# A change to a kernel

A Trainium2 kernel in Tile. Each change is traced through the code before it is run; then its result is given, and at the end why.

## The inputs

From the reference program:

~~~python
kernel_name = 'mk_perceiver_d1_seqx_r2_5fee95'
~~~

The reference program's inputs, by name, type and shape:

~~~text
x: float32 [32, 64, 512]
ctx_1024: float32 [32, 1601, 512]
mask_BxS2_bk0: bool [32, 1601]
L0_xattn_rms_scale: float32 [512]
L0_xattn_q_w: float32 [4, 512, 128]
L0_xattn_kv_w: float32 [2, 1, 512, 128]
L0_xattn_out_w: float32 [4, 128, 512]
L0_attn_WQ: float32 [512, 512]
L0_attn_WK: float32 [512, 512]
L0_attn_WV: float32 [512, 512]
L0_attn_WO: float32 [512, 512]
L0_ffn_W_fc: float32 [2048, 512]
L0_ffn_ln_w: float32 [2048]
L0_ffn_ln_b: float32 [2048]
L0_ffn_W_proj: float32 [512, 2048]
~~~

## The kernel

This version passes the check below. Parts that the changes do not touch are left out, as marked.

~~~python
from contextlib import ExitStack
import numpy as np
import concourse.bass as bass
import concourse.tile as tile
from concourse import mybir
from concourse._compat import with_exitstack
from concourse.masks import make_identity
F32 = mybir.dt.float32
I32 = mybir.dt.int32
F32R = mybir.dt.float32r
U8 = mybir.dt.uint8
AF = mybir.ActivationFunctionType
ALU = mybir.AluOpType
AX = mybir.AxisListType
PSUM = bass.MemoryType.PSUM
P = 128
B, T, D = 32, 64, 512
S = 1601
NT = B * T // P
DC = D // P
NH, HD = 4, 128
MASK_FILL = -2.3819763e38
HEADS, DK = 16, 32
CAUSAL_FILL = -3.0e38
FF = 2048
GT = 4
GT = 4
FC = FF // P
# ... lines 29 to 38 stand in the diff
def perceiver_kernel(ctx: ExitStack, tc: tile.TileContext, a: dict, out: bass.AP):
    nc = tc.nc
    x_in = a["x"].rearrange("b t d -> (b t) d")
    out2 = out.rearrange("b t d -> (b t) d")
    mem = a["ctx_1024"]
    const = ctx.enter_context(tc.tile_pool(name="const", bufs=1))
    xpool = ctx.enter_context(tc.tile_pool(name="xres", bufs=1))
    small = ctx.enter_context(tc.tile_pool(name="small", bufs=4))
    norm = ctx.enter_context(tc.tile_pool(name="norm", bufs=2))
    ident = const.tile([P, P], F32, name="ident")
    make_identity(nc, ident)
    ones = const.tile([P, P], F32, name="ones")
    nc.vector.memset(ones, 1.0)
    neghalf = const.tile([P, HEADS], F32, name="neghalf")
    nc.vector.memset(neghalf, -0.5)
    xs = [xpool.tile([P, D], F32, tag=f"x{t}", name=f"x{t}") for t in range(NT)]
    bank = const.tile([P, 4, FF], F32, name="bank")
    attention_weights = {
        k: bank[:, i].rearrange("p (c d) -> p c d", d=D) for i, k in enumerate(("WQ", "WK", "WV", "WO"))
    }
    qT_all = bank.rearrange("p c (s h t) -> p (c s) h t", h=NH, t=T)
    def centred(src, gain, eps, name):
        stats = small.tile([P, 6], F32, tag="stats", name=f"stats_{name}")
        nc.vector.bn_stats(stats, src)
        mv = small.tile([P, 2], F32, tag="mv", name=f"mv_{name}")
        nc.vector.bn_aggr(mv, stats)
        rs = small.tile([P, 1], F32, tag="rs", name=f"rs_{name}")
        nc.vector.tensor_scalar(rs, mv[:, 1:2], gain, eps, ALU.mult, ALU.add)
        nc.gpsimd.tensor_tensor(rs, rs, neghalf[:, 0:1], ALU.pow)
        xn = norm.tile([P, D], F32, tag="xn", name=f"xn_{name}")
        nc.vector.tensor_scalar(xn, src, mv[:, 0:1], rs, ALU.subtract, ALU.mult)
        return xn
    H = HD // 2
    wkv = const.tile([P, DC, 2, HD], F32, name="wkv")
    wo = const.tile([P, NH, D], F32, name="wo")
    turned_probs = wo.rearrange("p h (k q) -> p (h k) q", q=P)
    ints = const.tile([1, B + 1], I32, name="ints")
    with ExitStack() as st:
        q1 = st.enter_context(tc.tile_pool(name="q1", bufs=1))
        q2 = st.enter_context(tc.tile_pool(name="q2", bufs=2))
        q4 = st.enter_context(tc.tile_pool(name="q4", bufs=4))
        qs_t = st.enter_context(tc.tile_pool(name="qs_t", bufs=2, space=PSUM))
        qs_q = st.enter_context(tc.tile_pool(name="qs_q", bufs=4, space=PSUM))
        qs_r = st.enter_context(tc.tile_pool(name="qs_r", bufs=1, space=PSUM))
        wq = q1.tile([P, DC, NH, HD], F32, name="wq")
        scale1 = q1.tile([P, DC], F32, name="scale1")
        qcos = q1.tile([P, T], F32, name="qcos")
# ... lines 86 to 92 stand in the diff
            nc.sync.dma_start(raws[t], x_in[t * P : (t + 1) * P, :])
        nc.scalar.dma_start(scale1, a["rms"])
        fetch(0)
        for h in range(NH):
            (nc.sync if h % 2 else nc.scalar).dma_start(
                wq[:, :, h, :], a["L0_xattn_q_w"][h].rearrange("(c p) h -> p c h", p=P)
            )
        fetch(1)
        nc.scalar.dma_start(m8, a["maskE"])
        nc.sync.dma_start(qcos, a["qcos"])
        nc.sync.dma_start(qsin, a["qsin"])
        nc.scalar.dma_start(table, a["rank"])
        nc.scalar.dma_start(steps, a["steps"])
        fetch(2)
        fetch(3)
# ... lines 108 to 111 left out
        nc.scalar.dma_start(wo, a["L0_xattn_out_w"].rearrange("n h d -> h n d"))
        nc.vector.tensor_scalar(scale1, scale1, 1.0, None, ALU.add)
        def query_input(g):
            xT = q2.tile([P, DC, 2 * P], F32, tag="xT", name=f"xT_{g}")
            for i in range(2):
                t = 2 * g + i
                xn = centred(raws.pop(t), 1.0 + 1e-6, 1e-11, f"q{t}")
                tp = qs_t.tile([P, DC, P], F32, tag="tp", name=f"tpq_{t}")
                for c in range(DC):
                    nc.tensor.transpose(tp[:, c, :], xn[:, c * P : (c + 1) * P], ident)
                nc.scalar.copy(xT[:, :, i * P : (i + 1) * P], tp)
                if t + 4 < NT:
                    fetch(t + 4)
            return xT
        def queries(g, xT):
            for h in range(NH):
                ps = qs_q.tile([P, 4, T], F32, tag="q", name=f"q_{g}_{h}")
                for c in range(DC):
                    nc.tensor.matmul(
                        ps.rearrange("p b t -> p (b t)"),
                        wq[:, c, h, :],
                        xT[:, c, :],
                        start=(c == 0),
                        stop=(c == DC - 1),
                    )
                t = q2.tile([P, 4, T], F32, tag="rt", name=f"rtq_{g}_{h}")
                u = q2.tile([P, 4, T], F32, tag="ru", name=f"ruq_{g}_{h}")
                wide = lambda v: v.unsqueeze(1).to_broadcast([v.shape[0], 4, T])
                nc.vector.tensor_tensor(t[:H], ps[H:], wide(qsin[H:]), ALU.mult)
                nc.vector.tensor_tensor(t[H:], ps[:H], wide(qsin[:H]), ALU.mult)
                nc.vector.tensor_tensor(u, ps, wide(qcos), ALU.mult)
                nc.gpsimd.tensor_tensor(qT_all[:, 4 * g : 4 * g + 4, h, :], u, t, ALU.add)
# ... lines 144 to 158 stand in the diff
            nc.vector.tensor_tensor(own, key, table[:, 1], ALU.mult)
            mine = q1.tile([B, 1], F32, name="mine")
            nc.vector.tensor_reduce(mine, own, AX.X, ALU.add)
            above = q1.tile([B, B], F32, name="above")
            nc.vector.tensor_scalar(above, key, mine, None, ALU.is_gt)
            rank = q1.tile([B, 1], F32, name="rank")
            nc.vector.tensor_reduce(rank, above, AX.X, ALU.add)
            here = q1.tile([B, B], F32, name="here")
            nc.vector.tensor_scalar(here, table[:, 2], rank, None, ALU.is_equal)
            placed = qs_r.tile([P, 2, B], F32, tag="r", name="placed")
            nc.tensor.matmul(placed[:1, 0], mine, here, start=True, stop=True)
            nc.tensor.matmul(placed[:1, 1], table[:, 3, 0:1], here, start=True, stop=True)
            fits = q1.tile([1, 2, B], F32, name="fits")
            nc.vector.tensor_tensor(fits[:, 0], placed[:1, 0], table[:1, 4], ALU.is_lt)
            nc.vector.tensor_scalar(fits[:, 1], placed[:1, 0], float(B), None, ALU.is_ge)
            fit = q1.tile([1, 1], F32, name="fit")
            nc.vector.tensor_reduce(fit, fits.rearrange("p k b -> p (k b)"), AX.X, ALU.min)
# ... lines 176 to 178 left out
        for c in range(DC):
            (nc.gpsimd if c % 2 else nc.vector).tensor_scalar(
                wq[:, c], wq[:, c], scale1[:, c : c + 1], None, ALU.mult
            )
        for g in range(B // 4):
            after = query_input(g + 1) if g + 1 < B // 4 else None
            queries(g, xT)
            if g == 0:
                ranks()
                for c in range(DC):
                    nc.gpsimd.tensor_scalar(
                        wkv[:, c], wkv[:, c], scale1[:, c : c + 1], None, ALU.mult
                    )
            xT = after
    def load_attention_weights():
        for k, w in attention_weights.items():
            nc.sync.dma_start(w, a[f"L0_attn_{k}"].rearrange("(c p) d -> p c d", p=P))
    def sequence(i, engine=mybir.EngineType.SP):
        return nc.values_load(
            ints[:, i : i + 1],
            engines=[engine],
            min_val=0,
            max_val=B - 1,
            skip_runtime_bounds_check_because="a permutation of the sequences, made by ranking them",
        )
    def cross_last():
# ... lines 205 to 398 stand in the diff
        cw = st.enter_context(tc.tile_pool(name="cw", bufs=1))
        ctp = st.enter_context(tc.tile_pool(name="ctp", bufs=3))
        natp = st.enter_context(tc.tile_pool(name="natp", bufs=3))
        lgp = st.enter_context(tc.tile_pool(name="lgp", bufs=10))
        p3 = st.enter_context(tc.tile_pool(name="p3", bufs=3))
        p2 = st.enter_context(tc.tile_pool(name="p2", bufs=2))
        p1 = st.enter_context(tc.tile_pool(name="p1", bufs=1))
        ps_kv = st.enter_context(tc.tile_pool(name="ps_kv", bufs=3, space=PSUM))
        ps_lg = st.enter_context(tc.tile_pool(name="ps_lg", bufs=2, space=PSUM))
        ps_m = st.enter_context(tc.tile_pool(name="ps_m", bufs=2, space=PSUM))
        ps_e = st.enter_context(tc.tile_pool(name="ps_e", bufs=1, space=PSUM))
        H = HD // 2
        cts, nats, msqs, rstds = {}, {}, {}, {}
        kTs, vTs, vs, lgs, mxs, encTs = {}, {}, {}, {}, {}, {}
        def load_wide(b, k):
            s0, w = SPANS[k]
            ct = ctp.tile([P, DC, SPANS[-1][1]], F32, tag="ct", name=f"ct_{b}_{k}")
            src = a["ctxT"][b].rearrange("(c p) s -> p c s", p=P)
            nc.sync.dma_start(ct[:, :, :w], src[:, :, s0 : s0 + w])
            cts[b, k] = ct
        def load_long(b, c0):
            ids = range(c0, min(NC, c0 + 2))
            nat = natp.tile([P, 2, D], F32, tag="nat", name=f"nat_{b}_{c0}")
            if rows(ids[-1]) == P:
                src = mem[b, c0 * P : (ids[-1] + 1) * P, :]
                nc.sync.dma_start(nat, src.rearrange("(c p) d -> p c d", p=P))
            else:
                nc.sync.dma_start(nat[: rows(c0), 0, :], mem[b, c0 * P : S, :])
            nats[b, c0] = nat
        def squares(b, c0):
            if c0 == 0:
                msqs[b] = small.tile([P, NC], F32, tag="msq", name=f"msq_{b}")
                rstds[b] = small.tile([P, NC], F32, tag="rstd", name=f"rstd_{b}")
            nat = nats.pop((b, c0))
            for j, c in enumerate(range(c0, min(NC, c0 + 2))):
                n = rows(c)
                sq = p1.tile([P, D], F32, tag="sq", name=f"sq_{b}_{c}")
                nc.scalar.activation(
                    sq[:n], nat[:n, j, :], AF.Square, accum_out=msqs[b][:n, c : c + 1]
                )
        def inverse_rms(b, c0, c1):
            n = rows(c1 - 1) if c1 - c0 == 1 else P
            m, r = msqs[b][:n, c0:c1], rstds[b][:n, c0:c1]
            nc.vector.tensor_scalar(r, m, 1.0 / D, 1e-6, ALU.mult, ALU.add)
            nc.gpsimd.tensor_tensor(r, r, neghalf[:n, : c1 - c0], ALU.pow)
        load_wide(0, 0)
        kcos = cw.tile([P, S], F32, name="kcos")
        ksin = cw.tile([P, S], F32, name="ksin")
        nc.scalar.dma_start(kcos, a["kcos"])
        nc.scalar.dma_start(ksin, a["ksin"])
# ... lines 449 to 451 left out
        for t in range(NT):
            nc.scalar.dma_start(xs[t], x_in[t * P : (t + 1) * P, :])
        m8 = cw.tile([P, B, NC], U8, name="m8")
        nc.scalar.dma_start(m8, a["maskT"])
        bias = cw.tile([P, B, NC], F32, name="bias")
        nc.gpsimd.tensor_scalar(bias, m8, -1.0, -MASK_FILL, ALU.add, ALU.mult)
        def keys(b, k):
            s0, w = SPANS[k]
            if k == 0:
                kTs[b] = p2.tile([P, S], F32, tag="kT", name=f"kT_{b}")
            ps = ps_kv.tile([P, 512], F32, tag="kv", name=f"pk_{b}_{k}")
            for c in range(DC):
                nc.tensor.matmul(
                    ps[:, :w], wkv[:, c, 0], cts[b, k][:, c, :w], start=(c == 0), stop=(c == DC - 1)
                )
            t = p2.tile([P, SPANS[-1][1]], F32, tag="rt", name=f"rt_{b}_{k}")
            u = p2.tile([P, SPANS[-1][1]], F32, tag="ru", name=f"ru_{b}_{k}")
            at = slice(s0, s0 + w)
# ... lines 470 to 473 left out
        def values(b, k):
            w = SPANS[k][1]
            if k == 0:
                vs[b] = p2.tile([P, NC, HD], F32, tag="v", name=f"v_{b}")
            ct = cts.pop((b, k))
            ps = ps_kv.tile([P, 512], F32, tag="kv", name=f"pv_{b}_{k}")
# ... lines 480 to 486 left out
        def values_turned(b, k):
            vT, v, r = vTs.pop((b, k)), vs[b], rstds[b]
            tp = ps_m.tile([P, 4, HD], F32, tag="mm", name=f"vt_{b}_{k}")
# ... lines 490 to 505 left out
        def logits(b):
            qT = qT_all[:, b].rearrange("p h t -> p (h t)")
            kT, r = kTs.pop(b), rstds.pop(b)
            mx = p2.tile([P, 2, NQ], F32, tag="mx", name=f"mx_{b}")
            lgs[b] = []
            for c0 in range(0, NC, 2):
                ps = ps_lg.tile([P, 2, NQ], F32, tag="lg", name=f"ps_{b}_{c0}")
                lg = lgp.tile([P, 2, NQ], F32, tag="lg", name=f"lg_{b}_{c0}")
                ids = range(c0, min(NC, c0 + 2))
                for j, c in enumerate(ids):
                    n = rows(c)
                    nc.tensor.matmul(
                        ps[:n, j, :], kT[:, c * P : c * P + n], qT, start=True, stop=True
                    )
                for j, c in enumerate(ids):
                    n = rows(c)
                    nc.vector.tensor_scalar(
                        lg[:n, j, :],
                        ps[:n, j, :],
                        r[:n, c : c + 1],
                        bias[:n, b, c : c + 1],
                        ALU.mult,
                        ALU.add,
                    )
                n, m = rows(ids[-1]), len(ids)
                if c0 == 2:
                    nc.vector.tensor_tensor(mx, lgs[b][0], lg, ALU.max)
                elif c0 > 2:
                    nc.vector.tensor_tensor(mx[:n, :m], mx[:n, :m], lg[:n, :m], ALU.max)
                lgs[b].append(lg)
            nc.vector.tensor_tensor(mx[:, 0], mx[:, 0], mx[:, 1], ALU.max)
            mxs[b] = mx
        def exponentials(b):
            mx = mxs.pop(b)
            tp = ps_m.tile([P, 2, P], F32, tag="mm", name=f"mt_{b}")
            for j in range(2):
                nc.tensor.transpose(tp[:, j, :], mx[:, 0, j * P : (j + 1) * P], ident)
            top = small.tile([P, 2], F32, tag="top", name=f"top_{b}")
            nc.vector.tensor_reduce(top, tp, AX.X, ALU.max)
            diag = p1.tile([P, 2, P], F32, tag="diag", name=f"diag_{b}")
            for j in range(2):
                nc.vector.tensor_scalar(diag[:, j, :], ident, top[:, j : j + 1], None, ALU.mult)
            mb = ps_m.tile([P, NQ], F32, tag="mm", name=f"mb_{b}")
            nc.tensor.matmul(mb, ones, diag.rearrange("p j q -> p (j q)"), start=True, stop=True)
            for i, lg in enumerate(lgs[b]):
                m = min(2, NC - 2 * i)
                n = rows(2 * i + m - 1)
                part = lg[:n, :m]
                nc.vector.tensor_tensor(
                    part, part, mb[:n].unsqueeze(1).to_broadcast([n, m, NQ]), ALU.subtract
                )
                nc.scalar.activation(part, part, AF.Exp)
        def attend(b):
            lg, v = lgs.pop(b), vs.pop(b)
            enc = ps_e.tile([P, NQ], F32, tag="enc", name=f"enc_{b}")
            for c in range(NC):
                n = rows(c)
                nc.tensor.matmul(
                    enc, v[:n, c, :], lg[c // 2][:n, c % 2, :], start=(c == 0), stop=(c == NC - 1)
                )
            tot = p2.tile([P, 2, NQ], F32, tag="tot", name=f"tot_{b}")
            nc.gpsimd.tensor_tensor(tot, lg[0], lg[1], ALU.add)
            for i in range(2, len(lg)):
                m = min(2, NC - 2 * i)
                n = rows(2 * i + m - 1)
                nc.gpsimd.tensor_tensor(tot[:n, :m], tot[:n, :m], lg[i][:n, :m], ALU.add)
            nc.gpsimd.tensor_tensor(tot[:, 0], tot[:, 0], tot[:, 1], ALU.add)
            sums = ps_m.tile([P, NQ], F32, tag="mm", name=f"sums_{b}")
            nc.tensor.matmul(sums, ones, tot[:, 0], start=True, stop=True)
            inv = p2.tile([P, NQ], F32, tag="inv", name=f"inv_{b}")
            nc.vector.reciprocal(inv, sums)
            t, s = b // 2, b % 2
            if s == 0:
                encTs[t] = p2.tile([P, NH, P], F32, tag="encT", name=f"encT_{t}")
            nc.vector.tensor_tensor(
                encTs[t][:, :, s * T : (s + 1) * T],
                enc.rearrange("p (h t) -> p h t", h=NH),
                inv.rearrange("p (h t) -> p h t", h=NH),
                ALU.mult,
            )
        def cross_out(t):
            encT = encTs.pop(t)
            o = ps_m.tile([P, D], F32, tag="mm", name=f"xo_{t}")
            for h in range(NH):
                nc.tensor.matmul(
                    o, encT[:, h, :], wo[:, h, :], start=(h == 0), stop=(h == NH - 1)
                )
            nc.vector.tensor_tensor(xs[t], o, xs[t], ALU.add)
# ... lines 594 to 649 left out
            tot = psum.tile([P, D], F32, tag="mm", name=f"abstot_{name}")
# ... lines 651 to 667 left out
    def self_attention(wf, raw):
        st = ExitStack()
        aw = st.enter_context(tc.tile_pool(name="aw", bufs=1))
        p2 = st.enter_context(tc.tile_pool(name="a2", bufs=2))
        ps_m = st.enter_context(tc.tile_pool(name="as_m", bufs=3, space=PSUM))
# ... lines 673 to 693 left out
                tp = ps_m.tile([P, DC, P], F32, tag="mm", name=f"atp_{g}_{t}")
# ... lines 695 to 705 left out
                ps = ps_m.tile([P, GT * P], F32, tag="mm", name=f"a{w}_{g}_{m}")
# ... lines 707 to 718 left out
                ps = ps_m.tile([P, D], F32, tag="mm", name=f"aV_{g}_{i}")
# ... lines 720 to 762 left out
        def mix(g, t, s, V):
            pT = turned_probs
            for m in range(DC):
                tp = ps_m.tile([P, 4, P], F32, tag="mm", name=f"aptp_{g}_{t}_{m}")
                for r in range(4):
                    nc.tensor.transpose(tp[:, r, :], s[:, r, m, :], ident)
                eng = nc.vector.tensor_copy if m % 2 else nc.scalar.copy
# ... lines 770 to 784 left out
        def self_out(g, t, oT):
            ps = ps_m.tile([P, D], F32, tag="mm", name=f"aout_{g}_{t}")
# ... lines 787 to 793 left out
        for _ in heads(0, xT):
# ... lines 795 to 799 left out
        for i in range(NT):
            g, t = i // GT, i % GT
            if t == 0 and g + 1 < NT // GT:
                steps = heads(g + 1, xT)
# ... lines 804 to 821 left out
    def feed_forward(wf, p_ready, p_quarter, store):
        st = ExitStack()
# ... lines 824 to 827 left out
        ps_m = st.enter_context(tc.tile_pool(name="fs_m", bufs=2, space=PSUM))
        ps_t = st.enter_context(tc.tile_pool(name="fs_t", bufs=2, space=PSUM))
# ... lines 830 to 836 left out
        def hidden(t):
            xn = centred(xs[t], 1.0, 1e-5, f"f{t}")
            tp = ps_t.tile([P, DC, P], F32, tag="tp", name=f"ftp_{t}")
# ... lines 840 to 846 left out
            for k in range(4):
                cols = slice(k * D, (k + 1) * D)
                ps = ps_m.tile([P, D], F32, tag="mm", name=f"fh_{t}_{k}")
# ... lines 850 to 867 left out
        def turned(g, c, hs):
            tp = ps_t.tile([P, GT, P], F32, tag="tp", name=f"htp_{g}_{c}")
            for t in range(GT):
                nc.tensor.transpose(tp[:, t, :], hs[t][:, c * P : (c + 1) * P], ident)
            hT = wo[:, c % 4].rearrange("p (t q) -> p t q", q=P)
            nc.scalar.activation(
                hT, tp, AF.Identity, scale=lnw[:, c : c + 1], bias=lnb[:, c : c + 1]
            )
            hi = ft.tile([P, GT, P], F32R, tag="hTh", name=f"hTh_{g}_{c}")
            lo = ft.tile([P, GT, P], F32R, tag="hTl", name=f"hTl_{g}_{c}")
            halves(hi, lo, hT)
# ... lines 879 to 883 left out
        for g in range(NT // GT):
            after = []
            ys = [ps_y.tile([P, D], F32, tag="y", name=f"y_{g}_{t}") for t in range(GT)]
            ahead = [turned(g, 0, hs), turned(g, 1, hs)]
            for c in range(FC):
                if c + 2 < FC:
                    ahead.append(turned(g, c + 2, hs))
                parts = ahead.pop(0)
                for t in range(GT):
                    for i, part in enumerate(parts):
                        nc.tensor.matmul(
                            ys[t],
                            part[:, t, :],
# ... lines 897 to 900 left out
                if c in (0, 4, 8, 11) and g + 1 < NT // GT:
                    after.append(hidden((g + 1) * GT + len(after)))
            for t in range(GT):
                i = g * GT + t
                nc.vector.tensor_tensor(xs[i], ys[t], xs[i], ALU.add)
# ... lines 906 to 908 left out
    fits = nc.values_load(
# ... lines 910 to 912 left out
        skip_runtime_bounds_check_because="the result of a comparison",
# ... lines 914 to 919 left out
    def store_ranked(t):
        for i in (2 * t, 2 * t + 1):
            half = slice(i % 2 * T, i % 2 * T + T)
            put = nc.sync.dma_start(
                out[bass.ds(sequence(i), 1)].rearrange("b t d -> (b t) d"), xs[t][half, :]
            ).ins
            tc.declare_no_dep(put, group="stores", reason="each sequence is stored once, by its rank")
            tc.add_to_no_dep_group("stores", put)
    def store_plain(t):
        nc.sync.dma_start(out2[t * P : (t + 1) * P, :], xs[t])
    with tc.If(fits > 0) as ways:
        cross_last()
        rest(store_ranked)
    with ways.Else():
        cross_all()
        rest(store_plain)
def rotary(positions):
    half = HD // 2
    freq = np.float32(2.0 / HD) * np.arange(half, dtype=np.float32)
    timescale = np.float32(10000.0) ** freq
# ... lines 940 to 947 stand in the diff
    t[:, 1] = np.eye(B)
    t[:, 2] = ORDER
    t[:, 3] = np.arange(B)[:, None]
    t[:, 4] = B * (np.array(CAP) + 1)
    return t
def constants():
    kc, ks = rotary(np.arange(S))
    qc, qs = rotary(S + np.arange(T))
    q, k = np.arange(P)[:, None], np.arange(P)[None, :]
    seen = (q // T == k // T) & (k <= q)
    made = {
        "kcos": kc.T,
        "ksin": ks.T,
# ... lines 961 to 970 stand in the diff
    import concourse.bacc as bacc
    from concourse.bass_utils import run_bass_kernel_spmd
    given = {n: np.asarray(v) for n, v in inputs.items()}
    arrays = {n: given[n] for n in (
        "x", "ctx_1024", "L0_xattn_q_w", "L0_xattn_kv_w", "L0_xattn_out_w",
        "L0_attn_WQ", "L0_attn_WK", "L0_attn_WV", "L0_attn_WO",
    )}
    arrays["ctxT"] = given["ctx_1024"].transpose(0, 2, 1)
    padded = np.pad(given["mask_BxS2_bk0"], ((0, 0), (0, NC * P - S)))
    arrays["maskT"] = padded.reshape(B, NC, P).transpose(2, 0, 1)
    ends = np.pad(given["mask_BxS2_bk0"], ((0, 0), (NC * P - S, 0)))
    arrays["maskE"] = ends.reshape(B, NC, P)[:, ::-1].transpose(2, 0, 1)
    arrays["mask"] = given["mask_BxS2_bk0"]
    arrays["rms"] = given["L0_xattn_rms_scale"].reshape(DC, P).T
    arrays["W_fcT"] = given["L0_ffn_W_fc"].T
    arrays["W_projT"] = given["L0_ffn_W_proj"].T
    arrays["ln_w"] = given["L0_ffn_ln_w"].reshape(FC, P).T
    arrays["ln_b"] = given["L0_ffn_ln_b"].reshape(FC, P).T
    arrays.update(constants())
    arrays = {n: np.ascontiguousarray(v) for n, v in arrays.items()}
    nc = bacc.Bacc("TRN2", target_bir_lowering=False, num_devices=1)
    aps = {
        n: nc.dram_tensor(f"in_{n}_dram", v.shape, mybir.dt.from_np(v.dtype), kind="ExternalInput").ap()
        for n, v in arrays.items()
    }
    out = nc.dram_tensor("out_0_dram", (B, T, D), F32, kind="ExternalOutput").ap()
# ... lines 997 to 1000 left out
~~~

## The check

Each version is built for the chip and then run in the instruction-level simulator with its race detector on. The run must end, and the outputs must be finite and agree with the reference within bounds. A version can fail by a data race, a semaphore race, a deadlock, NaN or inf, wrong values, a read of memory that it has not written, or a refusal by the build. The simulator fills memory that was never written with NaN and refuses most reads of bytes that still belong to an earlier tile. Tile gives a tile its slot at its first write; tiles of one tag take their slots in the order in which the code first writes them, while other ready work may be reordered; a deadlock over slots is found when the kernel is built. The race detector takes semaphore waits and drains, with what follows from them, as order. Queue order serves between TensorE's matmuls and transposes, except in the row-tile case below; on another engine it does not order a compute instruction's write after an earlier compute instruction's read, whatever the distance. It also counts as data races, when nothing orders them, two engines on one PSUM bank and 32-partition quadrant, reads included; two matmuls from different row tiles of one tiling mode into one bank and quadrant; and two Pool instructions in which different Q7 cores both read or both write the same 16 partitions, the cores being counted from each operand's start partition. A wait on an engine's compute instruction covers its earlier compute instructions. Most reads of SBUF or PSUM bytes last written under another tensor's name are refused, padding included.

## Change 1, to the kernel above

~~~diff
--- before.py
+++ after.py
@@ -29,10 +29,24 @@
 NC = -(-S // P)
 NQ = NH * T
 SPANS = [(0, 3 * P), (3 * P, 3 * P), (6 * P, 3 * P), (9 * P, S - 9 * P)]
-CAPS = [4] * 5 + [3] * 14 + [2] * 9 + [1] * 4
-ORDER = [r for pair in zip(range(B // 2), range(B - 1, 0, -1)) for r in pair]
-CAP = [CAPS[r] for r in ORDER]
-WIN = max(CAPS)
+HALVES = [7] * 4 + [6] * 7 + [5] * 6 + [4] * 5 + [3] * 5 + [2] * 4 + [1]
+def paired():
+    order = []
+    for odd in (1, 0):
+        of = [r for r in range(B) if HALVES[r] % 2 == odd]
+        half = len(of) // 2
+        order += [(of[k], of[-1 - k]) for k in range(half)]
+    kinds = [(HALVES[r], HALVES[q]) for r, q in order]
+    turn = [(7, 1), (7, 3), (5, 3), (5, 5), (6, 4), (4, 4), (6, 2)]
+    return [r for kind in turn for pair, k in zip(order, kinds) if k == kind for r in pair]
+ORDER = paired()
+CAP = [HALVES[r] for r in ORDER]
+PAIRS = list(zip(CAP[::2], CAP[1::2]))
+WIN = max(map(sum, PAIRS)) // 2
+WHOLE = [(7, 1), (7, 3), (5, 5), (6, 4), (6, 2)]
+PART = {(5, 3): (7, 3), (4, 4): (6, 4)}
+TABLE = [WHOLE.index(PART.get(k, k)) for k in PAIRS]
+SKIP = [(sum(PART.get(k, k)) - sum(k)) // 2 for k in PAIRS]
 def rows(c):
     return min(P, S - c * P)
 @with_exitstack
@@ -86,7 +100,7 @@
         qsin = q1.tile([P, T], F32, name="qsin")
         m8 = q1.tile([P, B, NC], U8, name="m8")
         table = q1.tile([B, 5, B], F32, name="table")
-        steps = q1.tile([B, NC], F32, name="steps")
+        steps = q1.tile([B, 2, NC], F32, name="steps")
         raws = {}
         def fetch(t):
             raws[t] = q4.tile([P, D], F32, tag="xraw", name=f"xraw_{t}")
@@ -144,15 +158,27 @@
         def ranks():
             mf = q1.tile([P, B, NC], F32, name="mf")
             nc.vector.tensor_copy(mf, m8)
-            count = qs_r.tile([P, B, NC], F32, tag="r", name="count")
-            flat = lambda v: v.rearrange("p b c -> p (b c)")
-            nc.tensor.matmul(flat(count[:B]), ones[:, :B], flat(mf), start=True, stop=True)
-            tiles = q1.tile([B, B, NC], F32, name="tiles")
-            nc.vector.scalar_tensor_tensor(
-                tiles, count[:B], 0.0, steps.unsqueeze(1).to_broadcast([B, B, NC]), ALU.is_gt, ALU.mult
-            )
+            halves = q1.tile([B, B, 2, NC], F32, name="halves")
+            for k in range(2):
+                part = slice(k * T, (k + 1) * T)
+                count = qs_r.tile([P, B, NC], F32, tag="r", name=f"count_{k}")
+                nc.tensor.matmul(
+                    count[:B].rearrange("p b c -> p (b c)"),
+                    ones[part, :B],
+                    mf[part].rearrange("p b c -> p (b c)"),
+                    start=True,
+                    stop=True,
+                )
+                nc.vector.scalar_tensor_tensor(
+                    halves[:, :, k],
+                    count[:B],
+                    0.0,
+                    steps[:, k].unsqueeze(1).to_broadcast([B, B, NC]),
+                    ALU.is_gt,
+                    ALU.mult,
+                )
             need = q1.tile([B, B], F32, name="need")
-            nc.vector.tensor_reduce(need, tiles, AX.X, ALU.max)
+            nc.vector.tensor_reduce(need, halves.rearrange("p b k c -> p b (k c)"), AX.X, ALU.max)
             key = q1.tile([B, B], F32, name="key")
             nc.vector.scalar_tensor_tensor(key, need, float(B), table[:, 0], ALU.mult, ALU.add)
             own = q1.tile([B, B], F32, name="own")
@@ -205,194 +231,254 @@
         st = ExitStack()
         late2 = st.enter_context(tc.tile_pool(name="late2", bufs=2))
         late3 = st.enter_context(tc.tile_pool(name="late3", bufs=3))
-        ctp = st.enter_context(tc.tile_pool(name="ctp", bufs=3))
-        natp = st.enter_context(tc.tile_pool(name="natp", bufs=3))
         p1 = st.enter_context(tc.tile_pool(name="p1", bufs=1))
         p2 = st.enter_context(tc.tile_pool(name="p2", bufs=2))
         p3 = st.enter_context(tc.tile_pool(name="p3", bufs=3))
-        ps_lg = st.enter_context(tc.tile_pool(name="ps_lg", bufs=1, space=PSUM))
+        natp = st.enter_context(tc.tile_pool(name="natp", bufs=6))
+        ps_lg = st.enter_context(tc.tile_pool(name="ps_lg", bufs=2, space=PSUM))
         ps_pt = st.enter_context(tc.tile_pool(name="ps_pt", bufs=2, space=PSUM))
         ps_e = st.enter_context(tc.tile_pool(name="ps_e", bufs=1, space=PSUM))
         ps_m = st.enter_context(tc.tile_pool(name="ps_m", bufs=1, space=PSUM))
         ps_kv = st.enter_context(tc.tile_pool(name="ps_kv", bufs=2, space=PSUM))
-        kcos = p1.tile([P, WIN, HD], F32, name="kcos4")
-        ksin = p1.tile([P, WIN, HD], F32, name="ksin4")
-        cts, nats, m8s, biases, rstds, kns, vs, krs, kTs = {}, {}, {}, {}, {}, {}, {}, {}, {}
-        qss, probs, encTs = {}, {}, {}
-        def load(i):
-            v, c = sequence(i), CAP[i]
-            at = slice(S - c * P, S)
-            ct = ctp.tile([P, DC, WIN * P], F32, tag="ct", name=f"ct_{i}")
-            src = a["ctxT"][bass.ds(v, 1)].rearrange("b (c p) s -> p (b c) s", p=P)
-            nc.sync.dma_start(ct[:, :, : c * P], src[:, :, at])
-            cts[i] = ct
-            for j in range(0, c, 2):
-                n = min(2, c - j)
-                nat = natp.tile([P, 2, D], F32, tag="nat", name=f"nat_{i}_{j}")
-                src = mem[bass.ds(v, 1), S - (c - j) * P : S - (c - j - n) * P, :]
-                nc.sync.dma_start(nat[:, :n], src.rearrange("b (c p) d -> p (b c) d", p=P))
-                nats[i, j] = nat
-            m8s[i] = p3.tile([P, WIN * P], U8, tag="m8", name=f"m8_{i}")
-            nc.sync.dma_start(
-                m8s[i][:, : c * P], a["mask"][bass.ds(v, 1), at].to_broadcast([P, c * P])
-            )
-            t, half = i // 2, slice(i % 2 * T, i % 2 * T + T)
-            nc.sync.dma_start(xs[t][half, :], a["x"][bass.ds(v, 1)].rearrange("b t d -> (b t) d"))
-        def fetch_queries(i):
-            v = sequence(i)
-            qs = late3.tile([P, NQ], F32, tag="qs", name=f"qs_{i}")
-            nc.sync.dma_start(qs, qT_all[:, bass.ds(v, 1)].rearrange("p b h t -> p (b h t)"))
-            qss[i] = qs
-        def squares(i):
-            c = CAP[i]
-            ms = small.tile([P, WIN], F32, tag="ms", name=f"ms_{i}")
-            r = small.tile([P, WIN], F32, tag="rstd", name=f"rstd_{i}")
-            for j in range(c):
-                nat = nats[i, j // 2 * 2]
-                sq = p1.tile([P, D], F32, tag="sq", name=f"sq_{i}_{j}")
-                nc.scalar.activation(
-                    sq, nat[:, j % 2, :], AF.Square, accum_out=ms[:, j : j + 1]
-                )
-            nc.vector.tensor_scalar(r[:, :c], ms[:, :c], 1.0 / D, 1e-6, ALU.mult, ALU.add)
-            nc.gpsimd.tensor_tensor(r[:, :c], r[:, :c], neghalf[:, :c], ALU.pow)
-            rstds[i] = r
-            bias = p3.tile([P, WIN * P], F32, tag="bias", name=f"bias_{i}")
+        N = WIN * P
+        cts, nats, m8s, biases, mss, rstds, kvs, krs, kTs = {}, {}, {}, {}, {}, {}, {}, {}, {}
+        qss, probs, tops, tots, encTs, tabs = {}, {}, {}, {}, {}, {}
+        def tiles(p):
+            return sum(PAIRS[p]) // 2
+        def parts(p):
+            n, m = PAIRS[p]
+            return (0, n * T), (n * T, m * T)
+        def load(p):
+            vals = [sequence(2 * p + s) for s in range(2)]
+            ct = p2.tile([P, DC, N], F32, tag="ct", name=f"ct_{p}")
+            m8 = p3.tile([P, N], U8, tag="m8", name=f"m8_{p}")
+            for j in range(tiles(p)):
+                nats[p, j] = natp.tile([P, D], F32, tag="nat", name=f"nat_{p}_{j}")
+            for s, (v, (at, n)) in enumerate(zip(vals, parts(p))):
+                src = a["ctxT"][bass.ds(v, 1)].rearrange("b (c p) s -> p (b c) s", p=P)
+                nc.sync.dma_start(ct[:, :, at : at + n], src[:, :, S - n :])
+                done = 0
+                while done < n:
+                    j, row = divmod(at + done, P)
+                    w = min(P - row, n - done)
+                    src = mem[bass.ds(v, 1), S - n + done : S - n + done + w, :]
+                    nc.sync.dma_start(
+                        nats[p, j][row : row + w, :], src.rearrange("b s d -> (b s) d")
+                    )
+                    done += w
+                nc.sync.dma_start(
+                    m8[:, at : at + n], a["mask"][bass.ds(v, 1), S - n :].to_broadcast([P, n])
+                )
+                nc.sync.dma_start(
+                    xs[p][s * T : (s + 1) * T, :], a["x"][bass.ds(v, 1)].rearrange("b t d -> (b t) d")
+                )
+            cts[p], m8s[p] = ct, m8
+            kind, tabs[p] = TABLE[p], None
+            if p and kind == TABLE[p - 1]:
+                tabs[p] = tabs[p - 1]
+            else:
+                tabs[p] = p2.tile([P, 2, WIN, HD], F32, tag="tab", name=f"tab_{kind}")
+                nc.sync.dma_start(tabs[p], a["ktables"][kind])
+        def fetch_queries(p):
+            qs = late2.tile([P, 2, NQ], F32, tag="qs", name=f"qs_{p}")
+            for s in range(2):
+                v = sequence(2 * p + s)
+                nc.sync.dma_start(
+                    qs[:, s], qT_all[:, bass.ds(v, 1)].rearrange("p b h t -> p (b h t)")
+                )
+            qss[p] = qs
+        def square(p, j):
+            if j == 0:
+                mss[p] = small.tile([P, WIN], F32, tag="ms", name=f"ms_{p}")
+            sq = p1.tile([P, D], F32, tag="sq", name=f"sq_{p}_{j}")
+            nc.scalar.activation(
+                sq, nats.pop((p, j)), AF.Square, accum_out=mss[p][:, j : j + 1]
+            )
+        def inverse_rms(p):
+            n = tiles(p)
+            r = small.tile([P, WIN], F32, tag="rstd", name=f"rstd_{p}")
+            nc.vector.tensor_scalar(r[:, :n], mss.pop(p)[:, :n], 1.0 / D, 1e-6, ALU.mult, ALU.add)
+            nc.gpsimd.tensor_tensor(r[:, :n], r[:, :n], neghalf[:, :n], ALU.pow)
+            rstds[p] = r
+            bias = p2.tile([P, N], F32, tag="bias", name=f"bias_{p}")
             nc.gpsimd.tensor_scalar(
-                bias[:, : c * P], m8s.pop(i)[:, : c * P], -1.0, -MASK_FILL, ALU.add, ALU.mult
-            )
-            biases[i] = bias
-        def project(i, j):
+                bias[:, : n * P], m8s.pop(p)[:, : n * P], -1.0, -MASK_FILL, ALU.add, ALU.mult
+            )
+            biases[p] = bias
+        def project(p, j):
             if j == 0:
-                kns[i] = p2.tile([P, WIN, HD], F32, tag="kn", name=f"kn_{i}")
-                vs[i] = late3.tile([P, WIN, HD], F32, tag="v", name=f"v_{i}")
-            ps = ps_kv.tile([P, 2, HD], F32, tag="kv", name=f"kv_{i}_{j}")
+                kvs[p] = late3.tile([P, WIN, 2, HD], F32, tag="kv", name=f"kv_{p}")
+            ps = ps_kv.tile([P, 2, HD], F32, tag="kv", name=f"kvp_{p}_{j}")
             for c in range(DC):
                 nc.tensor.matmul(
                     ps.rearrange("p k h -> p (k h)"),
-                    cts[i][:, c, j * P : (j + 1) * P],
+                    cts[p][:, c, j * P : (j + 1) * P],
                     wkv[:, c].rearrange("p k h -> p (k h)"),
                     start=(c == 0),
                     stop=(c == DC - 1),
                 )
-            r = rstds[i][:, j : j + 1]
-            nc.scalar.activation(kns[i][:, j, :], ps[:, 0], AF.Copy, scale=r)
-            nc.scalar.activation(vs[i][:, j, :], ps[:, 1], AF.Copy, scale=r)
-        def rotate(i):
-            c = CAP[i]
-            kn = kns.pop(i)[:, :c]
-            co, si = kcos[:, WIN - c :], ksin[:, WIN - c :]
-            u = p1.tile([P, WIN, HD], F32, tag="ru", name=f"ru_{i}")
-            t = p1.tile([P, WIN, HD], F32, tag="rt", name=f"rt_{i}")
-            kr = p2.tile([P, WIN, HD], F32, tag="kr", name=f"kr_{i}")
-            nc.gpsimd.tensor_tensor(u[:, :c], kn, co, ALU.mult)
-            nc.vector.tensor_tensor(t[:, :c, :H], kn[:, :, H:], si[:, :, H:], ALU.mult)
-            nc.vector.tensor_tensor(t[:, :c, H:], kn[:, :, :H], si[:, :, :H], ALU.mult)
-            nc.gpsimd.tensor_tensor(kr[:, :c], u[:, :c], t[:, :c], ALU.add)
-            krs[i] = kr
-        def turn_keys(i):
-            c, kr = CAP[i], krs.pop(i)
-            tp = ps_m.tile([P, WIN * P], F32, tag="mm", name=f"kt_{i}")
-            for j in range(c):
-                nc.tensor.transpose(tp[:, j * P : (j + 1) * P], kr[:, j, :], ident)
-            kTs[i] = p2.tile([P, WIN * P], F32, tag="kT", name=f"kT_{i}")
-            nc.vector.tensor_copy(kTs[i][:, : c * P], tp[:, : c * P])
-        def logits(i):
-            n, qs, kT, bias = CAP[i] * P, qss.pop(i), kTs.pop(i), biases.pop(i)
-            ps = ps_lg.tile([P, 2, WIN * P], F32, tag="lg", name=f"lgp_{i}")
-            pr = late3.tile([P, 2, WIN * P], F32, tag="pr", name=f"pr_{i}")
+            nc.scalar.activation(kvs[p][:, j], ps, AF.Copy, scale=rstds[p][:, j : j + 1])
+        def rotate(p):
+            n, at = tiles(p), SKIP[p]
+            kn = kvs[p][:, :n, 0]
+            co, si = (tabs[p][:, k, at : at + n] for k in range(2))
+            t = p1.tile([P, WIN, HD], F32, tag="rt", name=f"rt_{p}")
+            kr = p2.tile([P, WIN, HD], F32, tag="kr", name=f"kr_{p}")
+            nc.gpsimd.tensor_tensor(kr[:, :n], kn, co, ALU.mult)
+            nc.vector.tensor_tensor(t[:, :n, :H], kn[:, :, H:], si[:, :, H:], ALU.mult)
+            nc.vector.tensor_tensor(t[:, :n, H:], kn[:, :, :H], si[:, :, :H], ALU.mult)
+            nc.gpsimd.tensor_tensor(kr[:, :n], kr[:, :n], t[:, :n], ALU.add)
+            krs[p] = kr
+        def turn_keys(p):
+            n, kr = tiles(p), krs.pop(p)
+            kT = p2.tile([P, N], F32, tag="kT", name=f"kT_{p}")
+            for j0 in range(0, n, 4):
+                m = min(4, n - j0)
+                tp = ps_m.tile([P, 4 * P], F32, tag="mm", name=f"kt_{p}_{j0}")
+                for j in range(m):
+                    nc.tensor.transpose(tp[:, j * P : (j + 1) * P], kr[:, j0 + j, :], ident)
+                nc.vector.tensor_copy(kT[:, j0 * P : (j0 + m) * P], tp[:, : m * P])
+            kTs[p] = kT
+        def logits(p, s):
+            if s == 0:
+                probs[p] = late3.tile([P, 2, N], F32, tag="pr", name=f"pr_{p}")
+                tops[p] = small.tile([P, 2, 2], F32, tag="top", name=f"top_{p}")
+            at, n = parts(p)[s]
+            cols = slice(at, at + n)
             for k in range(2):
+                ps = ps_lg.tile([P, 512], F32, tag="lg", name=f"lgp_{p}_{s}_{k}")
                 nc.tensor.matmul(
-                    ps[:, k, :n], qs[:, k * P : (k + 1) * P], kT[:, :n], start=True, stop=True
-                )
-            top = small.tile([P, 2], F32, tag="top", name=f"top_{i}")
-            tot = small.tile([P, 2], F32, tag="tot", name=f"tot_{i}")
-            for k in range(2):
+                    ps[:, :n],
+                    qss[p][:, s, k * P : (k + 1) * P],
+                    kTs[p][:, cols],
+                    start=True,
+                    stop=True,
+                )
                 nc.vector.tensor_tensor_reduce(
-                    pr[:, k, :n],
-                    ps[:, k, :n],
-                    bias[:, :n],
+                    probs[p][:, k, cols],
+                    ps[:, :n],
+                    biases[p][:, cols],
                     1.0,
                     CAUSAL_FILL,
                     ALU.add,
                     ALU.max,
-                    top[:, k : k + 1],
-                )
-            nc.vector.tensor_scalar(top, top, -1.0, None, ALU.mult)
+                    tops[p][:, s, k : k + 1],
+                )
+            nc.vector.tensor_scalar(tops[p][:, s], tops[p][:, s], -1.0, None, ALU.mult)
+        def exponentials(p, s):
+            if s == 0:
+                tots[p] = small.tile([P, 2, 2], F32, tag="tot", name=f"tot_{p}")
+            at, n = parts(p)[s]
             for k in range(2):
+                part = probs[p][:, k, at : at + n]
                 nc.scalar.activation(
-                    pr[:, k, :n],
-                    pr[:, k, :n],
+                    part,
+                    part,
                     AF.Exp,
-                    bias=top[:, k : k + 1],
-                    accum_out=tot[:, k : k + 1],
-                )
-            nc.vector.reciprocal(tot, tot)
-            for k in range(2):
-                nc.vector.tensor_scalar(
-                    pr[:, k, :n], pr[:, k, :n], tot[:, k : k + 1], None, ALU.mult
-                )
-            probs[i] = pr
-        def turn_probs(i):
-            c, pr = CAP[i], probs.pop(i)
-            pT = late2.tile([P, WIN, NQ], F32, tag="pT", name=f"pT_{i}")
-            for j in range(0, c, 2):
-                n = min(2, c - j)
-                tp = ps_pt.tile([P, 2, NQ], F32, tag="pt", name=f"pt_{i}_{j}")
-                for l in range(n):
+                    bias=tops[p][:, s, k : k + 1],
+                    accum_out=tots[p][:, s, k : k + 1],
+                )
+        def normalise(p):
+            nc.vector.reciprocal(tots[p], tots[p])
+            for s, (at, n) in enumerate(parts(p)):
+                for k in range(2):
+                    part = probs[p][:, k, at : at + n]
+                    nc.vector.tensor_scalar(part, part, tots[p][:, s, k : k + 1], None, ALU.mult)
+        def turn_probs(p):
+            n, pr = tiles(p), probs.pop(p)
+            pT = late2.tile([P, WIN, NQ], F32, tag="pT", name=f"pT_{p}")
+            for j in range(0, n, 2):
+                m = min(2, n - j)
+                tp = ps_pt.tile([P, 2, NQ], F32, tag="pt", name=f"pt_{p}_{j}")
+                for l in range(m):
                     at = slice((j + l) * P, (j + l + 1) * P)
                     for k in range(2):
                         nc.tensor.transpose(tp[:, l, k * P : (k + 1) * P], pr[:, k, at], ident)
-                eng = nc.scalar.copy if j else nc.vector.tensor_copy
-                eng(pT[:, j : j + n], tp[:, :n])
+                eng = nc.vector.tensor_copy if j == 2 else nc.scalar.copy
+                eng(pT[:, j : j + m], tp[:, :m])
             return pT
-        def attend(i, pT):
-            c, v = CAP[i], vs.pop(i)
-            enc = ps_e.tile([P, NQ], F32, tag="enc", name=f"enc_{i}")
-            for j in range(c):
-                nc.tensor.matmul(enc, v[:, j, :], pT[:, j, :], start=(j == 0), stop=(j == c - 1))
-            t, s = i // 2, i % 2
-            if s == 0:
-                encTs[t] = late2.tile([P, NH, P], F32, tag="encT", name=f"encT_{t}")
+        def attend(p, pT):
+            kv = kvs.pop(p)
+            enc = ps_e.tile([P, 2, NQ], F32, tag="enc", name=f"enc_{p}")
+            for s, (at, n) in enumerate(parts(p)):
+                done = 0
+                while done < n:
+                    j, row = divmod(at + done, P)
+                    w = min(P - row, n - done)
+                    nc.tensor.matmul(
+                        enc[:, s],
+                        kv[row : row + w, j, 1],
+                        pT[row : row + w, j],
+                        start=(done == 0),
+                        stop=(done + w == n),
+                    )
+                    done += w
+            encT = late2.tile([P, NH, 2, T], F32, tag="encT", name=f"encT_{p}")
             nc.scalar.copy(
-                encTs[t][:, :, s * T : (s + 1) * T], enc.rearrange("p (h t) -> p h t", h=NH)
-            )
-        def cross_out(t):
-            encT = encTs.pop(t)
-            o = ps_m.tile([P, D], F32, tag="mm", name=f"xo_{t}")
+                encT.rearrange("p h s t -> p s h t"), enc.rearrange("p s (h t) -> p s h t", h=NH)
+            )
+            encTs[p] = encT
+        def cross_out(p):
+            encT = encTs.pop(p)
+            o = ps_m.tile([P, D], F32, tag="mm", name=f"xo_{p}")
             for h in range(NH):
                 nc.tensor.matmul(
-                    o, encT[:, h, :], wo[:, h, :], start=(h == 0), stop=(h == NH - 1)
-                )
-            nc.vector.tensor_tensor(xs[t], o, xs[t], ALU.add)
+                    o,
+                    encT[:, h].rearrange("p s t -> p (s t)"),
+                    wo[:, h, :],
+                    start=(h == 0),
+                    stop=(h == NH - 1),
+                )
+            nc.vector.tensor_tensor(xs[p], o, xs[p], ALU.add)
         load(0)
-        nc.sync.dma_start(kcos, a["kcos4"])
-        nc.sync.dma_start(ksin, a["ksin4"])
         load(1)
-        squares(0)
-        for i in range(B + 2):
-            if i + 2 < B:
-                load(i + 2)
-            if i < B:
-                fetch_queries(i)
-                for j in range(CAP[i] - 1):
-                    project(i, j)
-            if 0 < i <= B:
-                turn_keys(i - 1)
-            if i < B:
-                project(i, CAP[i] - 1)
-                cts.pop(i)
-                rotate(i)
-            if i + 1 < B:
-                squares(i + 1)
-            pT = turn_probs(i - 2) if i > 1 else None
-            if 0 < i <= B:
-                logits(i - 1)
-            if i > 1:
-                attend(i - 2, pT)
-            if i > 2 and i % 2:
-                cross_out((i - 3) // 2)
-            if i == B - 1:
-                load_attention_weights()
+        for j in range(tiles(0)):
+            square(0, j)
+        inverse_rms(0)
+        for p in range(NT + 2):
+            now, last, old = p < NT, 0 < p <= NT, p > 1
+            n = tiles(p) if now else 0
+            ahead = tiles(p + 1) if p + 1 < NT else 0
+            def step(j):
+                project(p, j)
+                if j < ahead:
+                    square(p + 1, j)
+            if now:
+                fetch_queries(p)
+                if p == NT - 1:
+                    load_attention_weights()
+                for j in range(n - 2):
+                    step(j)
+            if last:
+                turn_keys(p - 1)
+            if now:
+                step(n - 2)
+            if last:
+                logits(p - 1, 0)
+            if old:
+                pT = turn_probs(p - 2)
+            if last:
+                exponentials(p - 1, 0)
+                logits(p - 1, 1)
+            if now:
+                step(n - 1)
+                cts.pop(p)
+                for j in range(n, ahead):
+                    square(p + 1, j)
+                if p + 2 < NT:
+                    load(p + 2)
+                if ahead:
+                    inverse_rms(p + 1)
+            if last:
+                exponentials(p - 1, 1)
+            if old:
+                attend(p - 2, pT)
+            if last:
+                normalise(p - 1)
+            if now:
+                rotate(p)
+            if old:
+                cross_out(p - 2)
         st.close()
     def cross_all():
         st = ExitStack()
@@ -940,8 +1026,10 @@
     rad = positions.astype(np.float32)[:, None] / timescale
     cos, sin = np.cos(rad), np.sin(rad)
     return np.concatenate([cos, cos], 1), np.concatenate([sin, -sin], 1)
-def by_tile(table):
-    return table[S - WIN * P :].reshape(WIN, P, HD).transpose(1, 0, 2)
+def rotations(k):
+    at = np.concatenate([np.arange(S - n * T, S) for n in k])
+    t = np.stack(rotary(at)).reshape(2, -1, P, HD).transpose(2, 0, 1, 3)
+    return np.pad(t, ((0, 0), (0, 0), (0, WIN - t.shape[2]), (0, 0)))
 def ranking_table():
     t = np.zeros((B, 5, B))
     t[:, 0] = B - 1 - np.arange(B)
@@ -961,10 +1049,9 @@
         "qcos": qc.T * HD**-0.5,
         "qsin": qs.T * HD**-0.5,
         "cmask": np.where(seen, 0.0, CAUSAL_FILL),
-        "kcos4": by_tile(kc),
-        "ksin4": by_tile(ks),
+        "ktables": np.stack([rotations(k) for k in WHOLE]),
         "rank": ranking_table(),
-        "steps": np.tile(np.arange(1, NC + 1), (B, 1)),
+        "steps": np.tile([2 * np.arange(1, NC + 1), 2 * np.arange(1, NC + 1) - 1], (B, 1, 1)),
     }
     return {n: np.ascontiguousarray(v, dtype=np.float32) for n, v in made.items()}
 def kernel(**inputs):
~~~

### Trace

1. Hunks in order.
- Constants: `HALVES` counts 64-row halves per rank; adds `PAIRS`, `WHOLE`, `TABLE`, `SKIP` and redefines `WIN`.
- `steps` becomes `[B, 2, NC]`.
- `ranks()`: two `count` matmuls of tag `r` (`qs_r`, bufs=1) on partitions 0:64 and 64:128; new tile `halves`.
- `cross_last`: rewritten per pair. `ps_lg` has 2 bufs of one bank, `natp` has 6 bufs, new tags `tab` and `kv`, `enc` is `[P, 2, NQ]`, and `attend` uses partial-row matmuls.
- Host: `rotations`, `ktables`, the `steps` table.

2. Constants by hand. Ranks: 7 → 0-3, 6 → 4-10, 5 → 11-16, 4 → 17-21, 3 → 22-26, 2 → 27-30, 1 → 31.
Odd list: 0-3, 11-16, 22-26, 31, sixteen entries. Pairs (0,31) (7,1); (1,26), (2,25), (3,24) (7,3); (11,23), (12,22) (5,3); (13,16), (14,15) (5,5).
Even list: 4-10, 17-21, 27-30, sixteen entries. Pairs (4,30) to (7,27) (6,2) four times; (8,21), (9,20), (10,19) (6,4); (17,18) (4,4).
`PAIRS` in turn: (7,1), (7,3)×3, (5,3)×2, (5,5)×2, (6,4)×3, (4,4), (6,2)×4. That is 16 = NT, and every kind is in `turn`. `WIN` = 5, `N` = 640; `tiles` = 4, 5,5,5, 4,4, 5,5, 5,5,5, 4, 4,4,4,4.

3. Rotary tables. (5,3) borrows (7,3) with `SKIP` = 1: the table holds positions S-448..S then S-192..S, and skipping 128 rows leaves S-320..S then S-192..S, which is the (5,3) layout. (4,4) from (6,4) likewise. `TABLE` = 0, 1×5, 2×2, 3×4, 4×4, five loads over two slots. `load(p+2)` for a new kind takes the slot of the kind two back, whose last `rotate` came in an earlier trip: kind 2 loads at p=4, and kind 0 was last read at p=0. The table is written whole by the padded DMA.

4. Ranking. `maskE` is left-padded and reversed by tile, so tile c=0 is the last 128 positions. Partitions 0:64 are the farther half and get step 2(c+1); partitions 64:128 get 2(c+1)-1. This matches `steps`. `table[:, 4]` = `B * (CAP + 1)` compares in the same unit.
Do the two `count` matmuls, from row tiles (0,0) and (64,0), race in one bank? With bufs=1 `count_1` receives the slot only after `count_0` is released, which follows the vector read `count[:B]` of the first result. That wait chain orders them.

5. Which branch runs. `tc.If(fits > 0)` selects `cross_last` when the drawn mask fits the caps. The input generator is not printed. The staircase in `HALVES` is finer than the old `CAPS` and is cut to one specific distribution, so `cross_last` is taken as the live path; this is an inference from the constants.

6. PSUM count in `cross_last`: `ps_lg` 2, `ps_pt` 2, `ps_e` 1 (`[P, 2, 256]` fp32 = 2048 B), `ps_m` 1, `ps_kv` 2. Total 8 banks, as before (2+2+1+1+2). SBUF grows: `ct` goes from 3×8192 to 2×10240 B, `kv` is 3×5120, `pr` 3×5120, `pT` 2×5120, `tab` 2×5120. Parts of the kernel, tiles of `const` and `small` among them, are left out, so the exact total cannot be formed.

7. Slots of `nat`, six bufs. `load(0)` writes 4 tiles and `load(1)` wants 5, nine in all. Tiles (1,2)..(1,4) wait for `square(0, j)`, which needs only `load(0)`, so the prologue frees them. `load(p+2)` stands after all `square(p+1, j)` in the code. No cycle. Each `nat` tile is filled whole: for (7,1), tile 3 gets rows 0:64 from s=0 and rows 64:128 from s=1.

8. Other tags. `ct` (2): `load(p+2)` follows `step(n-1)`, the last reader of `ct_p`. `qs` (2): `fetch_queries(p)` reuses the slot of p-2, read by `logits` in trip p-1. `kv` (3): `kv_p` reuses p-3, read by `attend` in trip p-1. `bias` (2): `inverse_rms(p+1)` follows `logits(p-1, 1)` in the same trip. `pr` (3) and `kT` (2) close the same way. `load_attention_weights()` overwrites `bank` after the last `fetch_queries(15)` in code order, and Tile draws that dependency on one tile.

9. Coverage of reads. `logits` writes `probs[p][:, k, cols]` for both parts, together columns 0..tiles·128, which is what `turn_probs` reads. The widest part is 448 ≤ 512. `tots` is filled in all four entries before `normalise`. The fused `nc.scalar.activation(kvs[p][:, j], ps, AF.Copy, scale=...)` writes both k and v of tile j.

10. `attend`, trip for pair 0, (7,1), `parts` = (0,448), (448,64):
- s=0: done 0,128,256 → j=0,1,2, row 0, w=128; done 384 → j=3, row 0, w=64, `stop`.
- s=1: at=448 → j=3, row=64, w=64, `start` and `stop`.
So two adjacent instructions are
`matmul(enc[:, 0], kv[0:64, 3, 1], pT[0:64, 3])` and `matmul(enc[:, 1], kv[64:128, 3, 1], pT[64:128, 3])`.
Both have K=64 and M=128, hence one tiling mode. The Trainium skill's page "TensorE: Matmul & The Clock Gate" states that the row position follows the operands' start partition: rows 0 and 64 are different row tiles.

11. Where do they write? `enc = ps_e.tile([P, 2, NQ], ...)` is a single bank; `enc[:, 0]` is bytes 0..1023 and `enc[:, 1]` bytes 1024..2047, both on all 128 partitions, so all four quadrants are shared. The Trainium skill's page "PSUM — Partial Sum Buffer" states that different row tiles may not access one bank at the same time, that software must synchronise them, and that different addresses in the bank do not help.

12. Does anything order them? Between two TensorE instructions Tile gives queue order only, and the check does not accept that across row tiles. A semaphore chain would need the second matmul to wait on something that follows the first. Its inputs are `kv` of pair p and `pT[64:128, 3]`, produced by the same copy `eng(pT[:, j : j + m], tp[:, :m])` that feeds the first matmul, which precedes both. The only reader of `enc` is the `nc.scalar.copy` after the loop, and the columns are disjoint. No wait lies between them. The same adjacent pair recurs for (7,3) at j=3, and for (5,3) and (5,5) at j=2: eight pairs in all. Even kinds use only full 128-row matmuls. The old `attend` had only full-row matmuls, so this hazard is new.

13. Accumulation bits. The `start` of s=1 clears the bits of the bank after group s=0 has issued its last matmul; data stays, and later s=1 matmuls add on bits set by their own first write. Values would be right apart from the collision.

14. Weighing. Steps 2-4, 6-9 and 13 close. The fault of steps 10-12 is unordered on every schedule once `cross_last` runs, and is first met at `attend(0, pT)` in trip p=2. Less likely alternatives: an SBUF refusal at build that cannot be summed, or a mask that sends the run to the unchanged `cross_all`. The forecast is a PSUM row-tile race in `enc`.

Verdict before the run: it fails with a data race (chance of passing: 17 in 100).

### Result

The version failed with a data race.

~~~text
PsumBankConflict: PSUM bank conflict (core 0): PE WRITE(enc_1_1395) and the earlier PE WRITE(enc_1_1395) both use PSUM bank 4, partitions 0-31, and nothing orders them: the earlier instruction is PE instruction #329 and engine PE is only synchronized with PE instructions through #317. PSUM collision: two Tensor Engine matmuls from different row tiles (stationary operands at SBUF partitions 0 and 64, tiling mode 64x128) write the same PSUM bank quadrant (partitions 0-127 and 0-127) without ordering. The PE array runs different row tiles of one tiling mode concurrently; on trn2 this is NRT error 1004 (PSUM_COLLISION) at 4 or more fp32 columns per matmul and silently wrong sums at 1-2 columns.
Prior Instruction I-1399 :  PE Matmult out=[dt.float32@enc_1_1395_set:[[512, 128], [1, 256]]] in=[dt.float32@pT_1_1332_set+768:[[1280, 64], [1, 256]], dt.float32@kv_1_1011_set+896:[[1280, 64], [1, 128]]] start_tensor_calc=False stop_tensor_calc=True tile_size=(64, 128) tile_position=(0, 0)  update:S[PE_49]+=4
Current Instruction I-1400 :  PE Matmult out=[dt.float32@enc_1_1395_set+256:[[512, 128], [1, 256]]] in=[dt.float32@pT_1_1332_set+82688:[[1280, 64], [1, 256]], dt.float32@kv_1_1011_set+82816:[[1280, 64], [1, 128]]] start_tensor_calc=True stop_tensor_calc=False tile_size=(64, 128) tile_position=(64, 0)  update:S[PE_49]++1
~~~

## Trying a fix

Steps 10 to 12 found it. I-1399 is the `enc[:, 0]` matmul at row tile (0, 0), I-1400 the `enc[:, 1]` one at (64, 0), offset 256, in bank 4. Offsets and flags (`start` without `stop`) show a (7,3) pair, not step 14's first. A wait can separate them.

~~~diff
--- before.py
+++ after.py
@@ -400,6 +400,7 @@
         def attend(p, pT):
             kv = kvs.pop(p)
-            enc = ps_e.tile([P, 2, NQ], F32, tag="enc", name=f"enc_{p}")
+            encT = late2.tile([P, NH, 2, T], F32, tag="encT", name=f"encT_{p}")
             for s, (at, n) in enumerate(parts(p)):
+                enc = ps_e.tile([P, NQ], F32, tag="enc", name=f"enc_{p}_{s}")
                 done = 0
                 while done < n:
@@ -407,5 +408,5 @@
                     w = min(P - row, n - done)
                     nc.tensor.matmul(
-                        enc[:, s],
+                        enc,
                         kv[row : row + w, j, 1],
                         pT[row : row + w, j],
@@ -414,8 +415,5 @@
                     )
                     done += w
-            encT = late2.tile([P, NH, 2, T], F32, tag="encT", name=f"encT_{p}")
-            nc.scalar.copy(
-                encT.rearrange("p h s t -> p s h t"), enc.rearrange("p s (h t) -> p s h t", h=NH)
-            )
+                nc.scalar.copy(encT[:, :, s], enc.rearrange("p (h t) -> p h t", h=NH))
             encTs[p] = encT
         def cross_out(p):
~~~

With `bufs=1`, the first matmul of s=1 waits for the copy that reads s=0, and that copy waits for the last s=0 matmul. The two row tiles are therefore ordered in all eight odd pairs. `ps_e` still takes one bank, so PSUM stays at eight, and `encT` keeps its layout. No slot cycle appears, since each copy follows its own matmuls. The remaining risk is a later fault hidden by this stop, in values or another race. Chance of passing: 85 in 100.

The patched version passed the check.

The run confirms that a separate `enc` per sequence, with `bufs=1`, passes the check; it was not run on a chip. The patch cures the fault: the slot's wait puts the copy of s=0 between the row tiles. It makes the s=1 matmuls wait for that copy also in the eight even pairs, whose 128-row matmuls needed no wait.

## Why change 1 failed

The deciding rule is on the Trainium skill's page "PSUM — Partial Sum Buffer": different row tiles may not use one bank at once, and software must order them. The message agrees. The earlier `attend` issued only 128-row matmuls, where queue order serves. By that page a chip is harmed too: error 1004 from 4 fp32 columns up, and these matmuls write 256 (not run on a chip).

The trace in hindsight. Steps 10 to 12 decided it, with the right cause. Step 14 is false in "first met at `attend(0, pT)` in trip p=2": the message reports `enc_1`, which is `attend(1, pT)` in trip p=3. Pair 0 has the same two matmuls at tile 3, and the message does not say why it went unreported, so step 12's "No wait lies between them" is confirmed for pair 1 only, and step 14's "unordered on every schedule" is not shown. Step 6 lists `ct` under growth, but its bytes fall from 24576 to 20480. Step 5 guessed the branch from constants, and step 6 left SBUF unsummed. The failing run settles both: the build fit and `cross_last` ran. The patched version passed, so the check found no second fault behind the first.

To carry over. When a change slices matmul operands into different row tiles of one tiling mode, here 64 rows starting at partitions 0 and 64, check which PSUM bank and quadrants each such matmul writes: disjoint columns of one bank and quadrant still collide unless a wait or an explicit drain separates them. One cure is to give each row tile its own PSUM tile, so that it has either another bank or the wait for the slot.
